# A change to a kernel

A Trainium2 kernel in raw Bass. Each change is traced through the code before it is run; then its result is given, and at the end why.

## The inputs

From the reference program:

~~~python
kernel_name = 'mk_audio_tower_d2_tok_audfeat768_r4_f1310f'
~~~

The reference program's inputs, by name, type and shape:

~~~text
x: float32 [16, 512, 192]
L0_tok_w_qkv: float32 [576, 192]
L0_tok_b_qkv: float32 [576]
L0_tok_w_proj: float32 [192, 192]
L0_tok_b_proj: float32 [192]
L0_attn_qkv_w: float32 [576, 192]
L0_attn_qkv_b: float32 [576]
L0_attn_qkv_B: float32 [576, 192]
L0_attn_proj_w: float32 [192, 192]
L0_attn_proj_b: float32 [192]
L0_attn_proj_B: float32 [192, 192]
L0_ffn_ln1_g: float32 [192]
L0_ffn_ln1_b: float32 [192]
L0_ffn_qkv_w: float32 [192, 576]
L0_ffn_proj_w: float32 [192, 192]
L0_ffn_proj_b: float32 [192]
L0_ffn_ln2_g: float32 [192]
L0_ffn_ln2_b: float32 [192]
L0_ffn_gate_w: float32 [192, 8]
L0_ffn_gate_b: float32 [8]
L0_ffn_w1: float32 [8, 192, 768]
L0_ffn_b1: float32 [8, 768]
L0_ffn_w2: float32 [8, 768, 192]
L0_ffn_b2: float32 [8, 192]
L1_attn_w_qkv: float32 [576, 192]
L1_attn_w_proj: float32 [192, 192]
L1_attn_b_proj: float32 [192]
L1_ffn_w1: float32 [768, 192]
L1_ffn_b1: float32 [768]
L1_ffn_w2: float32 [192, 768]
L1_ffn_b2: float32 [192]
~~~

## The kernel

This version passes the check below. Parts that the changes do not touch are left out, as marked.

~~~python
from contextlib import ExitStack
import numpy as np
import concourse.bass as bass
from concourse import mybir
from concourse.alu_op_type import AluOpType as ALU
ACT = mybir.ActivationFunctionType
F32 = mybir.dt.float32
BF16 = mybir.dt.bfloat16
I32 = mybir.dt.int32
U32 = mybir.dt.uint32
X = mybir.AxisListType.X
P = 128
B = 16
N_IN = 512
C = 192
HEADS = 12
HD = C // HEADS
STRIDE = 4
WINDOWS = 2
WQ = 64
HC = C // 2
GROUPS = 3
EXPERTS = 8
HIDDEN = 768
HT = HIDDEN // P
T = B * P
TG = 512
NG = T // TG
LN_EPS = 1e-5
SCALE = float(HD) ** -0.5
OT_REG = 0.1
SINKHORN_ITERS = 10
DIAG_VAL = 1000.0
Q_EPS = 1e-8
# ... lines 35 to 50 stand in the diff
    "a_pad": "tok_k",
    "a_q": "tok_pooled",
    "a_qT": "tok_v",
# ... lines 54 to 60 left out
    "a_zero": "tok0_pturned",
    "t_exp": "tok0_pT_a",
    "t_first": "tok0_pT_b",
# ... lines 64 to 86 stand in the diff
    ("at_w", HC, 2 * 3 * C), ("at_b", P, 3 * C), ("at_pw", HC, 2 * C), ("at_pb", P, C),
    ("ff_w", HC, 2 * 3 * C), ("ff_pw", HC, 2 * C), ("ff_pb", P, C), ("ln1_g", HC, 2), ("ln1_b", HC, 2),
    ("ln2_g", HC, 2), ("ln2_b", HC, 2), ("gate_w", HC, 2 * EXPERTS), ("gate_b", P, EXPERTS),
# ... lines 90 to 93 left out
OFFSET = {}
_at = 0
for _name, _rows, _cols in LAYOUT:
    OFFSET[_name] = (_at, _rows, _cols)
    _at += _cols
PACKED = _at
TOK_CONSTS = OFFSET["at_w"][0]
def build(nc, x, packed, w1, w2, out):
    with ExitStack() as ctx:
        def sb(name, shape, dt=F32):
            return ctx.enter_context(nc.sbuf_tensor(name, shape, dt))
        sems = {}
# ... lines 106 to 112 stand in the diff
                if part in group:
                    return stage + "_" * parts.index(group), group.index(part)
            return name, 0
        def after(name, n):
            return sem(name), n + B * shared(name)[1]
        def sem(name):
            name = shared(name)[0]
            if name not in sems:
                sems[name] = ctx.enter_context(nc.semaphore(name))
            return sems[name]
        ps = [ctx.enter_context(nc.psum_tensor(f"ps{s}", [P, 4, 512], F32)) for s in range(STREAMS)]
        consts = sb("consts", [P, PACKED])
        def const(name):
            at, rows, cols = OFFSET[name]
            return consts[0:rows, at:at + cols]
        def chunks(name):
            return const(name).rearrange("p (c n) -> p c n", c=2)
        ident = sb("ident", [P, P])
        identb = sb("identb", [P, P], BF16)
# ... lines 132 to 136 left out
        hs = sb("hs", [P, B, C])
        logits = sb("logits", [P, B, EXPERTS])
        cw = sb("cw", [P, B, EXPERTS])
        ARENA = 9984
        FFW_AT = STREAMS * ARENA
        FEAT_AT = FFW_AT + HT * T // 2
        X3_AT = FEAT_AT + 2 * T
        XQ_AT = X3_AT + B * C
        big = sb("big", [P, XQ_AT + T])
        arena = big[:, 0:FFW_AT].rearrange("p (s n) -> p s n", s=STREAMS)
        featT = big[0:HC, FEAT_AT:X3_AT].rearrange("p (c n) -> p c n", c=2)
        x3 = big[:, X3_AT:XQ_AT].rearrange("p (b c) -> p b c", b=B)
# ... lines 149 to 156 left out
        allstats = sb("allstats", [P, B, 6])
        meanvar = sb("meanvar", [P, B, 2])
        rstd = sb("rstd", [P, B])
        newton = sb("newton", [P, B])
        varp = sb("varp", [P, B])
# ... lines 162 to 171 left out
        bufs = []
        for s in range(STREAMS):
# ... lines 174 to 209 left out
            b.n2 = take(HEADS)
            b.stats12 = take(HEADS)
            b.maxdiag = take(HEADS, rows=HEADS)
            b.sv = take(HEADS)
# ... lines 214 to 219 stand in the diff
        HALF = HEADS // 2 * P
        def kernel32(i):
            at = i % SLOTS * SLOT
            return big[:, at:at + HEADS * P]
# ... lines 224 to 234 left out
        def l1_take(n, rows=P):
# ... lines 236 to 275 left out
        block = ctx.enter_context(nc.Block())
        def dve_stats(dve, part, s, n, keep):
            b = bufs[s]
            nc.vector.bn_stats(b.stats[:, 0:6], b.t1).then_inc(sem(f"{part}_stats"), 1)
            nc.vector.tensor_copy(keep, b.t1).then_inc(sem(f"{part}_kept"), 1)
            dve.wait_ge(*after(f"{part}_stats", n))
            nc.vector.tensor_scalar(allstats[:, bass.ds(n - 1, 1), :].rearrange("p o c -> p (o c)"),
                                    b.stats[:, 0:6], 1.0, None, ALU.mult).then_inc(sem(f"{part}_mv"), 1)
        def rsqrt_steps(y, v, t):
            yield lambda: nc.vector.tensor_scalar(y.bitcast(I32), v.bitcast(I32), -0.5, 1597463007.0,
                                                  ALU.mult, ALU.add)
            for _ in range(3):
                yield lambda: nc.vector.tensor_tensor(t, y, y, ALU.mult)
                yield lambda: nc.vector.scalar_tensor_tensor(out=t, in0=t, scalar=-0.5, in1=v, op0=ALU.mult,
# ... lines 290 to 376 stand in the diff
            for k in range(a):
                last = nc.vector.tensor_reduce(b.mx[:, k * g:(k + 1) * g], sc[:, k], X, ALU.max)
            last.then_inc(sem(f"{pre}_max"), 1)
            dve.wait_ge(*after(f"{pre}_max", n))
            p4 = b.p.rearrange("p (a g k) -> p a g k", a=a, g=g)
            for k in range(a):
                last = nc.vector.tensor_tensor(p4[:, k], sc[:, k],
                                               b.mx[:, k * g:(k + 1) * g].unsqueeze(2).to_broadcast([P, g, keys]),
                                               ALU.subtract)
            last.then_inc(sem(f"{pre}_shifted"), 1)
        def act_exp(act, pre, s, n):
            act.wait_ge(*after(f"{pre}_shifted", n))
            nc.scalar.activation(bufs[s].p, bufs[s].p, ACT.Exp, scale=SCALE).then_inc(sem(f"{pre}_probs"), 1)
        def pe_turn_probs(pe, pre, s, n):
            pe.wait_ge(*after(f"{pre}_probs", n))
            for k in range(HEADS):
                last = nc.tensor.transpose(ps[s][:, k // 4, (k % 4) * P:(k % 4 + 1) * P],
                                           bufs[s].p[:, k * P:(k + 1) * P], ident[:, :])
            last.then_inc(sem(f"{pre}_pturned"), 1)
        def act_probs(act, pre, s, n):
            act.wait_ge(*after(f"{pre}_pturned", n))
            nc.scalar.activation(bufs[s].pT[:, 0:8 * P],
                                 ps[s][:, 0:2, :].rearrange("p b n -> p (b n)"),
                                 ACT.Copy).then_inc(sem(f"{pre}_pT_a"), 1)
# ... lines 401 to 425 stand in the diff
            o = ps[s][:, 3, at:at + HEADS * (HD + 1)].rearrange("p (h d) -> p h d", h=HEADS)
            nc.vector.reciprocal(b.rec[:, :], o[:, :, HD]).then_inc(sem(f"{pre}_rec"), 1)
            dve.wait_ge(*after(f"{pre}_rec", n))
            nc.vector.tensor_tensor(b.on.rearrange("p (h d) -> p h d", h=HEADS), o[:, :, 0:HD],
                                    b.rec.unsqueeze(2).to_broadcast([P, HEADS, HD]),
                                    ALU.mult).then_inc(sem(f"{pre}_on"), 1)
        def pe_project(pe, pre, s, n, w):
            pe.wait_ge(*after(f"{pre}_onT", n))
            for c in range(2):
                last = nc.tensor.matmul(ps[s][:, 2, 0:C], bufs[s].onT[:, c, :], w[:, c, :],
                                        start=(c == 0), stop=(c == 1))
            last.then_inc(sem(f"{pre}_proj"), 1)
        def pairs(eng, head, pair):
            head(1)
            with eng.Fori(0, B - 3, STREAMS) as i:
                pair(i + 1, i + 3)
            pair(B - 1, None)
        def both(step, n0, *args):
            for s in range(STREAMS):
                step(s, n0 + s, *args)
        @block.sync
        def _(sp):
# ... lines 448 to 504 left out
        def _(pool):
# ... lines 506 to 512 left out
            for k in range(3):
                nc.gpsimd.affine_select(out=pick[:, :, :], in_=pick[:, :, :], compare_op=ALU.not_equal, fill=1.0,
                                        base=-k, pattern=[[-4, HEADS], [0, P]],
                                        channel_multiplier=1).then_inc(sem("pick_ready"), 1)
                pool.wait_ge(sem("pick_ready"), k + 1)
            for m, fill in ((ident, 1.0), (identb, 1.0), (diag_one, float(np.exp(SCALE) - 1.0))):
                nc.gpsimd.affine_select(out=m[:, :], in_=m[:, :], compare_op=ALU.not_equal, fill=fill, base=0,
                                        pattern=[[-1, P]], channel_multiplier=1).then_inc(sem("masks_ready"), 1)
# ... lines 521 to 526 stand in the diff
            nc.gpsimd.memset(big[:, 14336:14336 + B * HEADS * 32], 0.0).then_inc(sem("a_zero"), 1)
            nc.gpsimd.memset(l1_vx[:, :, :, HD:HD + 1].rearrange("p b h o -> p (b h) o"), 1.0).then_inc(sem("a_ones"), 1)
            def kernel_lo(i):
                pool.wait_ge(*after("t_exp", i + 1))
                nc.gpsimd.tensor_tensor(kernel_part(i, 1), kernel32(i), kernel_part(i, 0),
                                        ALU.subtract).then_inc(sem("t_klo"), 1)
# ... lines 533 to 548 left out
        def act_turned_all(act, pre, dst, gain=None, bias=None):
            for t in range(0, B, 2):
                act.wait_ge(sem(f"{pre}_xturned"), t + 2)
                bank = ps[t // 8][0:HC, t % 8 // 2, :].rearrange("p (t c n) -> p c t n", t=2, c=2)
                for c in range(2):
                    to = dst[:, c, t * P:(t + 2) * P].rearrange("p (t n) -> p t n", t=2)
# ... lines 555 to 587 left out
        def _(pe):
# ... lines 589 to 602 left out
                last.then_inc(sem(f"tok_{'qk'[part]}"), 1)
# ... lines 604 to 666 left out
            def tok_pair(old, new):
# ... lines 668 to 673 left out
                both(lambda s, n: pe_turn(pe, "tok_on", "tok_oturned", s, n, bufs[s].on, 3), old)
                both(lambda s, n: pe_project(pe, "tok", s, n, tok_pw), old)
                if new is not None:
                    both(tok_k, new)
# ... lines 678 to 703 stand in the diff
                for c in range(2):
                    last = nc.tensor.matmul(ps[0][:, 0, t * EXPERTS:(t + 1) * EXPERTS],
                                            feat32[:, c, t * P:(t + 1) * P], chunks("gate_w")[:, c, :],
# ... lines 707 to 801 left out
                last.then_inc(sem("t_sums"), 1)
# ... lines 803 to 810 left out
                last.then_inc(sem("t_uturned"), 1)
# ... lines 812 to 821 left out
                        last.then_inc(sem("t_urows"), 1)
# ... lines 823 to 825 left out
                    sem("t_maxturned"), 1)
# ... lines 827 to 829 left out
                                 start=True, stop=True).then_inc(sem("t_maxspread"), 1)
# ... lines 831 to 848 left out
                    last.then_inc(sem("t_pv"), 1)
# ... lines 850 to 854 left out
                last.then_inc(sem("t_oturned"), 1)
# ... lines 856 to 861 left out
                last.then_inc(sem("t_proj"), 1)
# ... lines 863 to 960 left out
        def _(act):
            loaded(act)
            def tok_kT(s, n):
                act.wait_ge(*after("tok_turned", n))
                nc.scalar.activation(bufs[s].kT.rearrange("p g t n -> p (g t n)"),
                                     ps[s][:, 0:3, :].rearrange("p b n -> p (b n)"),
                                     ACT.Copy).then_inc(sem("tok_kT"), 1)
            def tok_head(n):
                both(tok_kT, n)
            def tok_pair(old, new):
                for half in range(2):
                    both(lambda s, n: act_exp(act, f"tok{half}", s, n), old)
                    both(lambda s, n: act_probs(act, f"tok{half}", s, n), old)
                both(lambda s, n: act_turned(act, "tok_oturned", "tok_onT", s, n, bufs[s].onT, 3), old)
# ... lines 975 to 997 stand in the diff
            def split_weights(k, n):
                act.wait_ge(sem(f"moe_w1_{k}"), (n - (1 + k)) * 8 + 16)
                act.wait_ge(sem(f"moe_w2_{k}"), (n - (1 + k)) * 8 + 16)
                nc.scalar.activation(w1_parts[k][0], ew1[k], ACT.Copy)
                nc.scalar.activation(w2_parts[k][0], ew2[k], ACT.Copy).then_inc(sem("moe_w_hi"), 1)
            split_weights(0, 1)
            act.wait_ge(sem("moe_gap"), 1)
            nc.scalar.activation(gw[:, :, 1:2], gw[:, :, 3:4], ACT.Exp).then_inc(sem("moe_gapexp"), 1)
            act.wait_ge(sem("moe_cwturned"), 1)
            nc.scalar.activation(cwT, ps[1][0:EXPERTS, :, :].rearrange("p b n -> p (b n)"),
                                 ACT.Copy).then_inc(sem("moe_cwT"), 1)
            act.wait_ge(sem("moe_start"), 1)
            def expert(e, k, more):
# ... lines 1011 to 1013 left out
                for g in range(NG):
                    act.wait_ge(sem("moe_out"), e * B + k * B + g * 4 + 4)
                    for m in range(HT):
                        at = g * HT + m + 1
                        act.wait_ge(sem("moe_hidden"), e * (NG * HT) + k * NG * HT + at)
                        bias = b1cur[:, k, m:m + 1]
                        nc.scalar.activation(he_hi[g % 2][:, m, :], ps[0][:, (at - 1) % 4, :], ACT.Gelu, bias=bias)
                        act.wait_ge(sem("moe_he_lo"), e * (NG * HT) + k * NG * HT + at)
                        nc.scalar.activation(he[:, m, :], ps[0][:, (at - 1) % 4, :], ACT.Gelu,
                                             bias=bias).then_inc(sem("moe_gelu"), 1)
# ... lines 1024 to 1060 left out
                                     ps[1][0:4 * HEADS, 2, 0:P].bitcast(BF16), ACT.Copy).then_inc(sem("t_uT"), 1)
# ... lines 1062 to 1067 left out
                last.then_inc(sem("t_probs"), 1)
# ... lines 1069 to 1071 left out
                                     ACT.Copy).then_inc(sem("t_onT"), 1)
# ... lines 1073 to 1086 left out
            for g in range(NG):
                for m in range(HT):
                    k = g * HT + m
                    act.wait_ge(sem("q_up"), k + 1)
                    nc.scalar.activation(gelu_out[:, m, g * TG:(g + 1) * TG], ps[k % 8 // 4][:, k % 4, :],
                                         ACT.Gelu, bias=const("q_b1")[:, m:m + 1],
                                         scale=small[:, 48 + m:49 + m]).then_inc(sem("q_gelu"), 1)
        @block.vector
        def _(dve):
            for s in range(STREAMS):
                nc.vector.memset(bufs[s].qk_pad, 0.0).then_inc(sem("pads_ready"), 1)
                nc.vector.memset(bufs[s].v_ext, 1.0).then_inc(sem("pads_ready"), 1)
# ... lines 1099 to 1101 left out
            def link(ins):
                chain[0] += 1
                ins.then_inc(sem("dve_chain"), 1)
# ... lines 1105 to 1115 stand in the diff
                q4 = ps[s][:, 0:2, :].rearrange("p b n -> p (b n)").rearrange("p (t n) -> p n t", t=STRIDE)
                nc.vector.tensor_reduce(bufs[s].xn, q4[:, 0:C, :], X, ALU.max).then_inc(sem("tok_pooled"), 1)
            def tok_qk_pad(s, n):
# ... lines 1119 to 1171 left out
            def rstd_all(part):
                dve.wait_ge(*after(f"{part}_mv", B))
                for t in range(B):
                    ins = nc.vector.bn_aggr(meanvar[:, t, :], allstats[:, t, :])
                link(ins)
                link(nc.vector.tensor_scalar(varp[:, :], meanvar[:, :, 1], LN_EPS, None, ALU.add))
                for step in rsqrt_steps(rstd[:, :], varp[:, :], newton[:, :]):
# ... lines 1179 to 1221 stand in the diff
                    nc.vector.tensor_scalar(x3[:, t, :], src[:, t, :], meanvar[:, t, 0:1], rstd[:, t:t + 1],
                                            ALU.subtract, ALU.mult).then_inc(sem(f"{pre}_xn"), 1)
            normalize_all("gate", x3)
            dve.wait_ge(sem("gate_logits"), 1)
            nc.vector.tensor_tensor(logits[:, :, :], ps[0][:, 0, 0:B * EXPERTS].rearrange("p (b e) -> p b e", b=B),
                                    const("gate_b").unsqueeze(1).to_broadcast([P, B, EXPERTS]), ALU.add).then_inc(
                                        sem("gate_logits_kept"), 1)
            dve.wait_ge(sem("gate_logits_kept"), 1)
            dve.wait_ge(sem("ff_sum"), B)
            for t in range(B):
                ins = nc.vector.max(top8[:, t, :], logits[:, t, :])
            link(ins)
            for t in range(B):
                ins = nc.vector.max_index(idx8[:, t, :], top8[:, t, :], logits[:, t, :])
# ... lines 1236 to 1329 left out
                    nc.vector.reciprocal(l1_v[g % 4], s).then_inc(sem("t_x"), 1)
# ... lines 1331 to 1337 left out
                    nc.vector.tensor_tensor(parts[:, :, 2], rest, parts[:, :, 1], ALU.subtract).then_inc(sem("t_x"), 1)
                else:
                    nc.vector.tensor_tensor(parts[:, :, 1], x, parts[:, :, 0], ALU.subtract).then_inc(sem("t_x"), 1)
# ... lines 1341 to 1352 left out
                nc.vector.tensor_tensor(row_maxes, row_maxes, l1_v[g % 4], ALU.mult).then_inc(sem("t_rowmax"), 1)
# ... lines 1354 to 1358 left out
                                        ALU.mult, ALU.mult).then_inc(sem("t_maxdiag"), 1)
# ... lines 1360 to 1364 left out
                                        ALU.mult).then_inc(sem("t_z"), 1)
# ... lines 1366 to 1371 left out
                                        ALU.mult).then_inc(sem("t_on"), 1)
# ... lines 1373 to 1377 left out
                                        ALU.add).then_inc(sem("t_out"), 1)
# ... lines 1379 to 1554 left out
    for name, (at, n, cols) in OFFSET.items():
# ... lines 1556 to 1567 left out
~~~

## The check

Each version is built for the chip and then run in the instruction-level simulator with its race detector on. The run must end, and the outputs must be finite and agree with the reference within bounds. A version can fail by a data race, a semaphore race, a deadlock, NaN or inf, wrong values, a read of memory that it has not written, or a refusal by the build. The simulator fills memory that was never written with NaN and refuses most reads of bytes that still belong to an earlier tile.

## Change 1, to the kernel above

~~~diff
--- before.py
+++ after.py
@@ -35,16 +35,8 @@
 ROUND = 12582912.0
 STREAMS = 2
 SHARED = {
-    **{k: [("n0", "n1", "n3", "n5")] for k in ("stats", "kept")},
+    **{k: [("n0", "n5")] for k in ("stats", "kept")},
     "mv": [("n0", "n1", "n2", "n3", "n4", "n5")],
-    **{k: [("at", "ff")] for k in ("xn", "xturned", "xT")},
-    **{k: [("at", "ff")] for k in ("qkv", "pad", "qkturned", "qkT")},
-    **{k: [("tok1", "at", "ff")] for k in ("scores", "max", "shifted", "pturned")},
-    **{k: [("at", "ff")] for k in ("pT_hi", "pT_lo")},
-    "vhi": [("at", "ff")],
-    "probs": [("tok1", "at", "ff")],
-    **{k: [("tok", "at", "ff")] for k in ("pv", "rec", "on", "oturned", "onT", "proj")},
-    **{k: [("at", "ff")] for k in ("biased", "h")},
 }
 REUSED = {
     "a_ones": "tok_q",
@@ -64,23 +56,23 @@
     "t_gram": "tok0_pv",
     "t_klo": "tok1_pT_a",
     "t_ku": "tok1_pT_b",
-    "t_maxdiag": "ff_qkv",
-    "t_maxspread": "ff_pad",
-    "t_maxturned": "ff_qkturned",
-    "t_on": "ff_qkT",
-    "t_onT": "ff_pT_hi",
-    "t_oturned": "ff_pT_lo",
-    "t_out": "ff_xn",
-    "t_probs": "ff_vhi",
-    "t_proj": "ff_probs",
-    "t_pv": "ff_pv",
-    "t_rowmax": "ff_rec",
-    "t_sums": "ff_on",
-    "t_uT": "ff_oturned",
-    "t_urows": "ff_proj",
-    "t_uturned": "ff_biased",
-    "t_x": "ff_h",
-    "t_z": "ff_scores",
+    "t_maxdiag": "f_qk",
+    "t_maxspread": "f_v",
+    "t_maxturned": "f_vmade",
+    "t_on": "f_qkT",
+    "t_onT": "f_mT",
+    "t_oturned": "f_mturned",
+    "t_out": "f_xn",
+    "t_probs": "f_p",
+    "t_proj": "f_t",
+    "t_pv": "f_pv",
+    "t_rowmax": "f_s",
+    "t_sums": "f_on",
+    "t_uT": "f_oturned",
+    "t_urows": "f_proj",
+    "t_uturned": "f_max",
+    "t_x": "f_xT",
+    "t_z": "f_xturned",
 }
 LAYOUT = [
     ("tok_w", HC, 2 * 3 * C), ("tok_b", P, 3 * C), ("tok_pw", HC, 2 * C), ("tok_pb", P, C),
@@ -106,7 +98,7 @@
         def shared(name):
             if name in REUSED:
                 older, before = shared(REUSED[name])
-                return older, before + 1
+                return older, before + (2 if older.startswith("f_") else 1)
             part, _, stage = name.partition("_")
             parts = SHARED.get(stage, ())
             for group in parts:
@@ -214,6 +206,46 @@
             b.length = take(HEADS)
             assert used[0] <= ARENA, used
             bufs.append(b)
+        U = 2 * B
+        BLOCK = 4
+        TB = BLOCK * P
+        f_used = [0]
+        def f_take(n, rows=P):
+            at = f_used[0]
+            f_used[0] += n
+            assert f_used[0] <= FFW_AT
+            return big[0:rows, at:at + n]
+        f_xT = [f_take(2 * TB, HC + 1).rearrange("p (c n) -> p c n", c=2) for _ in range(2)]
+        f_q = [[f_take(2 * TB, HC).rearrange("p (c n) -> p c n", c=2) for _ in range(2)] for _ in range(2)]
+        f_k = [f_take(2 * TB, HC).rearrange("p (c n) -> p c n", c=2) for _ in range(2)]
+        f_ve = [f_take(HEADS * (HD + 1)).rearrange("p (h d) -> p h d", h=HEADS) for _ in range(8)]
+        f_pT = [f_take(HEADS * P) for _ in range(2)]
+        f_xn = [f_take(C) for _ in range(2)]
+        f_on = f_take(C)
+        f_onT = f_take(2 * P, HC + 1).rearrange("p (c n) -> p c n", c=2)
+        f_rec = f_take(HEADS)
+        f_mx = [f_take(HEADS // 2).bitcast(BF16) for _ in range(2)]
+        f_mT = [f_take(P // 2, HEADS).bitcast(BF16) for _ in range(2)]
+        f_pick = big[0:HEADS, FEAT_AT:FEAT_AT + HEADS * P // 2].bitcast(BF16).rearrange("p (h n) -> p h n", h=HEADS)
+        f_even, f_odd, f_zero = (big[0:HC, FEAT_AT + HEADS * P // 2 + k:FEAT_AT + HEADS * P // 2 + k + 1]
+                                 for k in range(3))
+        def f_head(k):
+            return k % 4 // 2 * (HEADS // 2) + k // 4 * 2 + k % 2
+        def f_weights(name):
+            at, _, cols = OFFSET[name]
+            return consts[0:HC + 1, at:at + cols].rearrange("p (c n) -> p c n", c=2)
+        def f_stage(u):
+            return ("at", "ff")[u // B]
+        def f_rows(u, c):
+            return slice(0, HC + 1 if c == 0 and u < B else HC)
+        def f_xturn_out(w):
+            if w < 8:
+                return ps[1 - w // 4][0:HC, w % 4, 0:2 * P]
+            return ps[1][0:HC, 3, 2 * P:4 * P]
+        def f_qk_bank(g):
+            return ps[0][0:HC, (3, 0, 1, 2)[g] if g < 4 else 3, :]
+        def f_v_out(w):
+            return ps[1][:, w, 0:C] if w < 4 else ps[0][:, 3, 0:C]
         L1_GROUPS = B // 2
         SLOTS = 8
         SLOT = 2 * HEADS * P
@@ -290,87 +322,19 @@
                                                              op1=ALU.mult)
                 yield lambda: nc.vector.scalar_tensor_tensor(out=y, in0=t, scalar=1.5, in1=y, op0=ALU.add,
                                                              op1=ALU.mult)
-        def dve_normalize(dve, pre, s, n, src, dst):
-            nc.vector.tensor_scalar(dst, src, meanvar[:, bass.ds(n - 1, 1), 0:1].rearrange("p o c -> p (o c)"),
-                                    rstd[:, bass.ds(n - 1, 1)], ALU.subtract, ALU.mult).then_inc(
-                                        sem(f"{pre}_xn"), 1)
         def pe_turn(pe, wait, done, s, n, src, bank, at=0):
             pe.wait_ge(*after(wait, n))
             for c in range(2):
                 last = nc.tensor.transpose(ps[s][0:HC, bank, at + c * P:at + (c + 1) * P],
                                            src[:, c * HC:(c + 1) * HC], ident[:, :])
             last.then_inc(sem(done), 1)
-        def act_turned(act, wait, done, s, n, dst, bank, gain=None, bias=None, at=0):
+        def act_turned(act, wait, done, s, n, dst, bank):
             act.wait_ge(*after(wait, n))
-            if gain is None:
-                nc.scalar.activation(dst, ps[s][0:HC, bank, at:at + 2 * P].rearrange("p (c n) -> p c n", c=2),
-                                     ACT.Copy).then_inc(sem(done), 1)
-                return
-            for c in range(2):
-                last = nc.scalar.activation(dst[:, c, :], ps[s][0:HC, bank, c * P:(c + 1) * P], ACT.Identity,
-                                            bias=bias[:, c:c + 1], scale=gain[:, c:c + 1])
-            last.then_inc(sem(done), 1)
-        def at_pe_qkv(pe, pre, s, n, w):
-            pe.wait_ge(*after(f"{pre}_xT", n))
-            xT = bufs[s].xT
-            for c in range(2):
-                nc.tensor.matmul(ps[s][:, 0, 0:2 * C], xT[:, c, 0:P], w[:, c, 0:2 * C],
-                                 start=(c == 0), stop=(c == 1))
-            for c in range(2):
-                last = nc.tensor.matmul(ps[s][:, 1, 0:C], xT[:, c, 0:P], w[:, c, 2 * C:3 * C],
-                                        start=(c == 0), stop=(c == 1))
-            last.then_inc(sem(f"{pre}_qkv"), 1)
-        def dve_split_v(dve, pre, s, n):
-            b = bufs[s]
-            nc.vector.tensor_copy(b.v_hi, b.v_ext[:, 0:HEADS, :]).then_inc(sem(f"{pre}_vhi"), 1)
-            dve.wait_ge(*after(f"{pre}_vhi", n))
-            nc.vector.tensor_tensor(b.v_lo, b.v_ext[:, 0:HEADS, :], b.v_hi, ALU.subtract)
-        def at_dve_qkv(dve, pre, s, n, bias):
-            b = bufs[s]
-            dve.wait_ge(*after(f"{pre}_qkv", n))
-            qk = ps[s][:, 0, 0:2 * C].rearrange("p (h d) -> p h d", d=HD)
-            v = ps[s][:, 1, 0:C].rearrange("p (h d) -> p h d", d=HD)
-            if bias is None:
-                nc.vector.tensor_copy(b.qk_pad[:, 0:2 * HEADS, 0:HD], qk)
-                last = nc.vector.tensor_copy(b.v_ext[:, 0:HEADS, 0:HD], v)
-            else:
-                bv = bias.rearrange("p (h d) -> p h d", d=HD)
-                nc.vector.tensor_tensor(b.qk_pad[:, 0:2 * HEADS, 0:HD], qk, bv[:, 0:2 * HEADS, :], ALU.add)
-                last = nc.vector.tensor_tensor(b.v_ext[:, 0:HEADS, 0:HD], v, bv[:, 2 * HEADS:, :], ALU.add)
-            last.then_inc(sem(f"{pre}_pad"), 1)
-            dve.wait_ge(*after(f"{pre}_pad", n))
-            dve_split_v(dve, pre, s, n)
-        def at_pe_turn_qk(pe, pre, s, n):
-            pe.wait_ge(*after(f"{pre}_pad", n))
-            b = bufs[s]
-            for g in range(2 * GROUPS):
-                last = nc.tensor.transpose(ps[s][:, g // 4, (g % 4) * P:(g % 4 + 1) * P],
-                                           b.qk_pad[:, 4 * g:4 * g + 4, :], ident[:, :])
-            last.then_inc(sem(f"{pre}_qkturned"), 1)
-        def at_act_qk(act, pre, s, n):
-            b = bufs[s]
-            act.wait_ge(*after(f"{pre}_qkturned", n))
-            flat = ps[s][:, 0:2, :].rearrange("p b n -> p (b n)")
-            nc.scalar.activation(b.kT[:, :, 0, :], flat[:, GROUPS * P:2 * GROUPS * P].rearrange(
-                "p (g n) -> p g n", g=GROUPS), ACT.Copy)
-            nc.scalar.activation(b.qT, flat[:, 0:GROUPS * P].rearrange("p (g n) -> p g n", g=GROUPS),
-                                 ACT.Copy).then_inc(sem(f"{pre}_qkT"), 1)
-        HEAD_ORDER = [g * 4 + j for g in range(GROUPS) for j in range(4)]
-        SUMS = 400
-        BANK_ORDER = (0, 2, 3, 1)
+            nc.scalar.activation(dst, ps[s][0:HC, bank, 0:2 * P].rearrange("p (c n) -> p c n", c=2),
+                                 ACT.Copy).then_inc(sem(done), 1)
         TOK_PV = 300
         def place(h):
             return (h % 4) * GROUPS + h // 4
-        def score_view(s):
-            return ps[s][:, :, 0:GROUPS * P].rearrange("p j (g k) -> p j g k", g=GROUPS)
-        def at_pe_scores(pe, pre, s, n):
-            b = bufs[s]
-            pe.wait_ge(*after(f"{pre}_qkT", n))
-            for h in HEAD_ORDER:
-                g, r = h // 4, 32 * (h % 4)
-                last = nc.tensor.matmul(ps[s][:, h % 4, g * P:(g + 1) * P], b.qT[r:r + HD, g, :],
-                                        b.kT[r:r + HD, g, 0, :], start=True, stop=True)
-            last.then_inc(sem(f"{pre}_scores"), 1)
         def dve_softmax_shift(dve, wait, pre, s, n, sc, a, g, keys):
             b = bufs[s]
             dve.wait_ge(*after(wait, n))
@@ -401,25 +365,6 @@
         def dve_probs(dve, pre, s, n):
             dve.wait_ge(*after(f"{pre}_pturned", n))
             nc.vector.tensor_copy(bufs[s].pT[:, 8 * P:12 * P], ps[s][:, 2, :]).then_inc(sem(f"{pre}_pT_b"), 1)
-        def at_act_probs(act, pre, s, n):
-            act.wait_ge(*after(f"{pre}_pturned", n))
-            nc.scalar.activation(bufs[s].pT_hi, ps[s][:, 0:3, :].rearrange("p b n -> p (b n)"),
-                                 ACT.Copy).then_inc(sem(f"{pre}_pT_hi"), 1)
-        def at_dve_probs(dve, pre, s, n):
-            dve.wait_ge(*after(f"{pre}_pT_hi", n))
-            nc.vector.tensor_tensor(bufs[s].pT_lo, ps[s][:, 0:3, :].rearrange("p b n -> p (b n)"),
-                                    bufs[s].pT_hi, ALU.subtract).then_inc(sem(f"{pre}_pT_lo"), 1)
-        def at_pe_pv(pe, pre, s, n):
-            b = bufs[s]
-            pe.wait_ge(*after(f"{pre}_pT_lo", n))
-            for h in range(HEADS):
-                for part in (b.pT_hi, b.pT_lo):
-                    for v in (b.v_hi, b.v_lo):
-                        last = nc.tensor.matmul(ps[s][:, 3, h * (HD + 1):(h + 1) * (HD + 1)],
-                                                part[:, place(h) * P:(place(h) + 1) * P], v[:, h, :],
-                                                start=(part is b.pT_hi and v is b.v_hi),
-                                                stop=(part is b.pT_lo and v is b.v_lo))
-            last.then_inc(sem(f"{pre}_pv"), 1)
         def dve_softmax_norm(dve, pre, s, n, at=0):
             b = bufs[s]
             dve.wait_ge(*after(f"{pre}_pv", n))
@@ -521,6 +466,16 @@
             nc.gpsimd.affine_select(out=diag_off[:, :, :], in_=diag_off[:, :, :], compare_op=ALU.not_equal,
                                     fill=-DIAG_VAL, base=0, pattern=[[0, GROUPS], [-1, P]],
                                     channel_multiplier=1).then_inc(sem("masks_ready"), 1)
+            nc.gpsimd.memset(f_pick, 0.0).then_inc(sem("f_ready"), 1)
+            nc.gpsimd.memset(f_even, 0.0).then_inc(sem("f_ready"), 1)
+            nc.gpsimd.memset(f_zero, 0.0).then_inc(sem("f_ready"), 1)
+            pool.wait_ge(sem("f_ready"), 3)
+            nc.gpsimd.affine_select(out=f_pick, in_=f_pick, compare_op=ALU.not_equal, fill=-1.0, base=0,
+                                    pattern=[[-1, HEADS], [0, P]], channel_multiplier=1).then_inc(sem("f_ready"), 1)
+            for r in range(GROUPS):
+                nc.gpsimd.memset(f_even[32 * r:32 * r + HD, :], 1.0).then_inc(sem("f_ready"), 1)
+            pool.wait_ge(sem("f_ready"), 7)
+            nc.gpsimd.tensor_scalar(f_odd, f_even, -1.0, 1.0, ALU.mult, ALU.add).then_inc(sem("f_ready"), 1)
             nc.gpsimd.iota(iota8[:, :], pattern=[[1, EXPERTS]], base=0, channel_multiplier=0,
                            allow_small_or_imprecise_dtypes=True).then_inc(sem("masks_ready"), 1)
             pool.wait_ge(sem("moe_done"), 1)
@@ -678,26 +633,121 @@
                     both(tok_v, new)
                     both(tok_turn_k, new)
             pairs(pe, tok_head, tok_pair)
+            def f_turn_x(w):
+                pe.wait_ge(sem("f_xn"), w + 1)
+                for c in range(2):
+                    last = nc.tensor.transpose(f_xturn_out(w)[:, c * P:(c + 1) * P],
+                                               f_xn[w % 2][:, c * HC:(c + 1) * HC], ident[:, :])
+                last.then_inc(sem("f_xturned"), 1)
+            def f_qk_piece(g):
+                block, part, co = g // 4, g % 4 // 2, g % 2
+                pe.wait_ge(sem("f_xT"), min(4 * block + 4 if g > 3 else 8, U))
+                if g > 4:
+                    pe.wait_ge(sem("f_v"), g)
+                w = f_weights(f_stage(4 * block) + "_w")
+                for c in range(2):
+                    rows = f_rows(4 * block, c)
+                    last = nc.tensor.matmul(f_qk_bank(g), w[rows, c, part * C + co * HC:part * C + (co + 1) * HC],
+                                            f_xT[block % 2][rows, c, :], start=(c == 0), stop=(c == 1))
+                last.then_inc(sem("f_qk"), 1)
+            def f_v_product(w):
+                pe.wait_ge(sem("f_xT"), 4 * (w // 4) + 4)
+                if w > 3:
+                    pe.wait_ge(sem("f_qkT"), min(w + 1, U))
+                wv = f_weights(f_stage(w) + "_w")
+                for c in range(2):
+                    rows = f_rows(w, c)
+                    last = nc.tensor.matmul(f_v_out(w), f_xT[w // 4 % 2][rows, c, w % 4 * P:(w % 4 + 1) * P],
+                                            wv[rows, c, 2 * C:3 * C], start=(c == 0), stop=(c == 1))
+                last.then_inc(sem("f_vmade"), 1)
+            def f_operands(u, k):
+                r, co, par = k // 4, k % 4 // 2, k % 2
+                rows, cols = slice(32 * r, 32 * r + 32), slice(u % 4 * P, (u % 4 + 1) * P)
+                return f_q[u // 4 % 2][par][rows, co, cols], f_k[u // 4 % 2][rows, co, cols]
+            def f_scores(u):
+                pe.wait_ge(sem("f_qkT"), 4 * (u // 4) + 4)
+                for slot in range(4):
+                    for r in range(GROUPS):
+                        q, k = f_operands(u, 4 * r + slot)
+                        last = nc.tensor.matmul(ps[0][:, r, slot * P:(slot + 1) * P], q, k, start=True, stop=True)
+                last.then_inc(sem("f_s"), 1)
+            def f_turn_max(u):
+                pe.wait_ge(sem("f_max"), u + 1)
+                nc.tensor.transpose(ps[0][0:HEADS, 0, 0:P // 2].bitcast(BF16), f_mx[u % 2],
+                                    identb[:, :]).then_inc(sem("f_mturned"), 1)
+            def f_turned_scores(u):
+                pe.wait_ge(sem("f_mT"), u + 1)
+                if u > 0:
+                    pe.wait_ge(sem("f_p"), u)
+                if u > 1:
+                    pe.wait_ge(sem("f_out"), u - 1)
+                for slot in range(4):
+                    cols = slice(slot * P, (slot + 1) * P)
+                    for r in range(GROUPS):
+                        nc.tensor.matmul(ps[1][:, r, cols], f_pick[:, 4 * r + slot, :], f_mT[u % 2],
+                                         start=True, stop=False, skip_group_check=True)
+                    for r in range(GROUPS):
+                        q, k = f_operands(u, 4 * r + slot)
+                        last = nc.tensor.matmul(ps[1][:, r, cols], k, q, start=False, stop=True,
+                                                skip_group_check=True)
+                last.then_inc(sem("f_t"), 1)
+            def f_pv(u):
+                pe.wait_ge(sem("f_p"), u + 1)
+                pe.wait_ge(sem("f_v"), u + 1)
+                if u > 0:
+                    pe.wait_ge(sem("f_onT"), u)
+                pe.wait_ge(sem("f_xT"), min(u + 9, U))
+                for k in range(HEADS):
+                    h = f_head(k)
+                    for w in range(2):
+                        at = k * P + w * WQ
+                        last = nc.tensor.matmul(ps[1][w * WQ:(w + 1) * WQ, 3, h * (HD + 1):(h + 1) * (HD + 1)],
+                                                f_pT[u % 2][:, at:at + WQ], f_ve[u % 8][:, h, :],
+                                                start=True, stop=True)
+                last.then_inc(sem("f_pv"), 1)
+            def f_turn_o(u):
+                pe.wait_ge(sem("f_on"), u + 1)
+                for c in range(2):
+                    last = nc.tensor.transpose(ps[1][0:HC, 3, c * P:(c + 1) * P], f_on[:, c * HC:(c + 1) * HC],
+                                               ident[:, :])
+                last.then_inc(sem("f_oturned"), 1)
+            def f_project(u):
+                pe.wait_ge(sem("f_onT"), u + 1)
+                pe.wait_ge(sem("f_p"), min(u + 2, U))
+                w = f_weights(f_stage(u) + "_pw")
+                for c in range(2):
+                    rows = slice(0, HC + 1 - c)
+                    last = nc.tensor.matmul(ps[1][:, 0, 0:C], f_onT[rows, c, :], w[rows, c, :],
+                                            start=(c == 0), stop=(c == 1))
+                last.then_inc(sem("f_proj"), 1)
             pe.wait_ge(sem("consts_loaded"), 16)
-            for pre, w, pw in (("at", chunks("at_w"), chunks("at_pw")), ("ff", chunks("ff_w"), chunks("ff_pw"))):
-                def at_head(n):
-                    both(lambda s, n: pe_turn(pe, f"{pre}_xn", f"{pre}_xturned", s, n, bufs[s].xn, 0), n)
-                    both(lambda s, n: at_pe_qkv(pe, pre, s, n, w), n)
-                    both(lambda s, n: at_pe_turn_qk(pe, pre, s, n), n)
-                def at_pair(old, new):
-                    both(lambda s, n: at_pe_scores(pe, pre, s, n), old)
-                    both(lambda s, n: pe_turn_probs(pe, pre, s, n), old)
-                    both(lambda s, n: at_pe_pv(pe, pre, s, n), old)
-                    if new is not None:
-                        both(lambda s, n: pe_turn(pe, f"{pre}_xn", f"{pre}_xturned", s, n, bufs[s].xn, 0), new)
-                    both(lambda s, n: pe_turn(pe, f"{pre}_on", f"{pre}_oturned", s, n, bufs[s].on, 3), old)
-                    for s in range(STREAMS):
-                        if new is not None:
-                            at_pe_qkv(pe, pre, s, new + s, w)
-                        pe_project(pe, pre, s, old + s, pw)
-                    if new is not None:
-                        both(lambda s, n: at_pe_turn_qk(pe, pre, s, n), new)
-                pairs(pe, at_head, at_pair)
+            pe.wait_ge(sem("f_ready"), 8)
+            pe.wait_ge(sem("f_bias_rows"), 5)
+            for w in range(8):
+                f_turn_x(w)
+            for w in range(4):
+                f_v_product(w)
+            for g in range(4):
+                f_qk_piece(g)
+            for u in range(-1, U + 1):
+                if u + 1 < U:
+                    f_scores(u + 1)
+                if u + 5 < U:
+                    f_qk_piece(u + 5)
+                if 0 < u:
+                    f_project(u - 1)
+                if u + 1 < U:
+                    f_turn_max(u + 1)
+                if 0 <= u < U:
+                    f_pv(u)
+                if u + 1 < U:
+                    f_turned_scores(u + 1)
+                if 0 <= u < U:
+                    f_turn_o(u)
+                if u + 5 < U:
+                    f_v_product(u + 5)
+                if u + 9 < U:
+                    f_turn_x(u + 9)
             pe_turn_all(pe, "gate")
             pe.wait_ge(sem("gate_feat"), B // 2)
             for t in range(B):
@@ -975,23 +1025,55 @@
                 if new is not None:
                     both(tok_kT, new)
             pairs(act, tok_head, tok_pair)
+            def f_x_out(w):
+                act.wait_ge(sem("f_xturned"), w + 1)
+                to, at = f_xT[w // 4 % 2][0:HC, :, w % 4 * P:(w % 4 + 1) * P], f_xturn_out(w)
+                if w < B:
+                    nc.scalar.activation(to, at.rearrange("p (c n) -> p c n", c=2), ACT.Copy).then_inc(sem("f_xT"), 1)
+                    return
+                for c in range(2):
+                    last = nc.scalar.activation(to[:, c, :], at[:, c * P:(c + 1) * P], ACT.Identity,
+                                                bias=const("ln1_b")[:, c:c + 1], scale=const("ln1_g")[:, c:c + 1])
+                last.then_inc(sem("f_xT"), 1)
+            def f_qk_out(g):
+                block, part, co = g // 4, g % 4 // 2, g % 2
+                act.wait_ge(sem("f_qk"), g + 1)
+                if part == 0:
+                    for par, mask in enumerate((f_even, f_odd)):
+                        last = nc.scalar.activation(f_q[block % 2][par][:, co, :], f_qk_bank(g), ACT.Identity,
+                                                    bias=f_zero, scale=mask)
+                else:
+                    last = nc.scalar.activation(f_k[block % 2][:, co, :], f_qk_bank(g), ACT.Copy)
+                last.then_inc(sem("f_qkT"), 1)
+            def f_max_out(u):
+                act.wait_ge(sem("f_mturned"), u + 1)
+                nc.scalar.activation(f_mT[u % 2], ps[0][0:HEADS, 0, 0:P // 2].bitcast(BF16),
+                                     ACT.Copy).then_inc(sem("f_mT"), 1)
+            def f_exp(u):
+                act.wait_ge(sem("f_t"), u + 1)
+                nc.scalar.activation(f_pT[u % 2], ps[1][:, 0:3, :].rearrange("p b n -> p (b n)"), ACT.Exp,
+                                     scale=SCALE).then_inc(sem("f_p"), 1)
+            def f_o_out(u):
+                act.wait_ge(sem("f_oturned"), u + 1)
+                act.wait_ge(sem("f_xturned"), min(u + 10, U))
+                nc.scalar.activation(f_onT[0:HC, :, :], ps[1][0:HC, 3, 0:2 * P].rearrange("p (c n) -> p c n", c=2),
+                                     ACT.Copy).then_inc(sem("f_onT"), 1)
             act.wait_ge(sem("consts_loaded"), 16)
-            for pre in ("at", "ff"):
-                gain, bias = (const("ln1_g"), const("ln1_b")) if pre == "ff" else (None, None)
-                def at_xT(s, n):
-                    act_turned(act, f"{pre}_xturned", f"{pre}_xT", s, n, bufs[s].xT[:, :, 0:P], 0, gain, bias)
-                def at_head(n):
-                    both(at_xT, n)
-                    both(lambda s, n: at_act_qk(act, pre, s, n), n)
-                def at_pair(old, new):
-                    both(lambda s, n: act_exp(act, pre, s, n), old)
-                    both(lambda s, n: at_act_probs(act, pre, s, n), old)
-                    if new is not None:
-                        both(at_xT, new)
-                    both(lambda s, n: act_turned(act, f"{pre}_oturned", f"{pre}_onT", s, n, bufs[s].onT, 3), old)
-                    if new is not None:
-                        both(lambda s, n: at_act_qk(act, pre, s, n), new)
-                pairs(act, at_head, at_pair)
+            act.wait_ge(sem("f_ready"), 8)
+            for w in range(8):
+                f_x_out(w)
+            for g in range(4):
+                f_qk_out(g)
+            for u in range(-1, U + 1):
+                if 0 < u:
+                    f_o_out(u - 1)
+                if 0 <= u and u + 8 < U:
+                    f_x_out(u + 8)
+                if u + 1 < U:
+                    if u + 5 < U:
+                        f_qk_out(u + 5)
+                    f_max_out(u + 1)
+                    f_exp(u + 1)
             act_turned_all(act, "gate", feat32, const("ln2_g"), const("ln2_b"))
             act.wait_ge(sem("gate_feat"), B // 2)
             nc.scalar.activation(feat_hi, feat32, ACT.Copy).then_inc(sem("gate_feat_hi"), 1)
@@ -1105,11 +1187,6 @@
                 dve.wait_ge(sem("dve_chain"), chain[0])
             def row(n, src=None):
                 return (hs if src is None else src)[:, bass.ds(n - 1, 1), :].rearrange("p o c -> p (o c)")
-            def residual(pre, s, n, h, bias, bank=2):
-                dve.wait_ge(*after(f"{pre}_proj", n))
-                nc.vector.tensor_tensor(bufs[s].t1, ps[s][:, bank, 0:C], bias, ALU.add).then_inc(sem(f"{pre}_biased"), 1)
-                dve.wait_ge(*after(f"{pre}_biased", n))
-                nc.vector.tensor_tensor(bufs[s].t1, h, bufs[s].t1, ALU.add).then_inc(sem(f"{pre}_h"), 1)
             tok_b = const("tok_b")
             def tok_pool(s, n):
                 dve.wait_ge(*after("tok_q", n))
@@ -1179,43 +1256,88 @@
                     link(step())
             dve.wait_ge(sem("consts_loaded"), 16)
             rstd_all("n0")
-            def at_pairs(pre, src, qkv_bias, finish):
-                def take_x(s, n):
-                    dve_normalize(dve, pre, s, n, row(n, src), bufs[s].xn)
-                def head(n):
-                    both(take_x, n)
-                    both(lambda s, n: at_dve_qkv(dve, pre, s, n, qkv_bias), n)
-                def pair(old, new):
-                    both(lambda s, n: dve_softmax_shift(dve, f"{pre}_scores", pre, s, n, score_view(s),
-                                                        4, GROUPS, P), old)
-                    if new is not None:
-                        both(take_x, new)
-                    both(lambda s, n: at_dve_probs(dve, pre, s, n), old)
-                    both(lambda s, n: dve_softmax_norm(dve, pre, s, n), old)
-                    for s in range(STREAMS):
-                        finish(s, old + s)
-                        if new is not None:
-                            at_dve_qkv(dve, pre, s, new + s, qkv_bias)
-                pairs(dve, head, pair)
-            def at_out(s, n):
-                residual("at", s, n, row(n), const("at_pb"))
-                dve.wait_ge(*after("at_h", n))
-                dve_stats(dve, "n1", s, n, row(n))
-            at_pairs("at", hs, const("at_b"), at_out)
-            rstd_all("n1")
-            for t in range(B):
-                nc.vector.tensor_scalar(x3[:, t, :], hs[:, t, :], meanvar[:, t, 0:1], rstd[:, t:t + 1],
-                                        ALU.subtract, ALU.mult).then_inc(sem("ff_x3"), 1)
-            for t in range(B):
-                dve.wait_ge(sem("ff_x3"), t + 1)
-                nc.vector.bn_stats(allstats[:, t, :], x3[:, t, :]).then_inc(sem("n2_mv"), 1)
-            rstd_all("n2")
-            def ff_out(s, n):
-                residual("ff", s, n, row(n, x3), const("ff_pb"))
-                dve.wait_ge(*after("ff_h", n))
-                dve_stats(dve, "n3", s, n, row(n, x3))
-                nc.vector.tensor_tensor(row(n), row(n), bufs[s].t1, ALU.add).then_inc(sem("ff_sum"), 1)
-            at_pairs("ff", x3, None, ff_out)
+            for name, row_of, cols in (("at_w", "at_b", 3 * C), ("at_pw", "at_pb", C), ("ff_pw", "ff_pb", C)):
+                nc.vector.tensor_copy(f_weights(name)[HC:HC + 1, 0, 0:cols], const(row_of)[HC:HC + 1, 0:cols]).then_inc(
+                    sem("f_bias_rows"), 1)
+            for k in range(2):
+                nc.vector.memset(f_xT[k][HC:HC + 1, 0, :], 1.0)
+            nc.vector.memset(f_onT[HC:HC + 1, 0, :], 1.0).then_inc(sem("f_bias_rows"), 1)
+            for k in range(8):
+                last = nc.vector.memset(f_ve[k][:, :, HD:HD + 1], 1.0)
+            last.then_inc(sem("f_bias_rows"), 1)
+            stats_taken = [B]
+            def f_stats(t, src):
+                nc.vector.bn_stats(allstats[:, t, :], src).then_inc(sem("n1_mv"), 1)
+                stats_taken[0] += 1
+            def f_rstd(block):
+                rows = slice(4 * block, 4 * block + 4)
+                dve.wait_ge(sem("n1_mv"), stats_taken[0])
+                for t in range(4 * block, 4 * block + 4):
+                    ins = nc.vector.bn_aggr(meanvar[:, t, :], allstats[:, t, :])
+                link(ins)
+                link(nc.vector.tensor_scalar(varp[:, rows], meanvar[:, rows, 1], LN_EPS, None, ALU.add))
+                for step in rsqrt_steps(rstd[:, rows], varp[:, rows], newton[:, rows]):
+                    link(step())
+            def f_take_x(w):
+                t = w % B
+                if w > 1:
+                    dve.wait_ge(sem("f_xturned"), w - 1)
+                nc.vector.tensor_scalar(f_xn[w % 2], (hs if w < B else x3)[:, t, :], meanvar[:, t, 0:1],
+                                        rstd[:, t:t + 1], ALU.subtract, ALU.mult).then_inc(sem("f_xn"), 1)
+            def f_take_v(w):
+                dve.wait_ge(sem("f_vmade"), w + 1)
+                nc.vector.tensor_copy(f_ve[w % 8][:, :, 0:HD], f_v_out(w).rearrange("p (h d) -> p h d", d=HD)).then_inc(
+                    sem("f_v"), 1)
+            def f_row_max(u):
+                dve.wait_ge(sem("f_s"), u + 1)
+                nc.vector.tensor_reduce(f_mx[u % 2], ps[0][:, 0:3, :].rearrange("p b n -> p (b n)").rearrange(
+                    "p (k n) -> p k n", n=P), X, ALU.max).then_inc(sem("f_max"), 1)
+            def f_normalize(u):
+                dve.wait_ge(sem("f_pv"), u + 1)
+                o = ps[1][:, 3, 0:HEADS * (HD + 1)].rearrange("p (h d) -> p h d", h=HEADS)
+                link(nc.vector.reciprocal(f_rec, o[:, :, HD]))
+                nc.vector.tensor_tensor(f_on.rearrange("p (h d) -> p h d", h=HEADS), o[:, :, 0:HD],
+                                        f_rec.unsqueeze(2).to_broadcast([P, HEADS, HD]), ALU.mult).then_inc(
+                                            sem("f_on"), 1)
+            def f_residual(u):
+                t = u % B
+                row = (hs if u < B else x3)[:, t, :]
+                dve.wait_ge(sem("f_proj"), u + 1)
+                nc.vector.tensor_tensor(row, ps[1][:, 0, 0:C], row, ALU.add).then_inc(sem("f_out"), 1)
+                dve.wait_ge(sem("f_out"), u + 1)
+                f_stats(t, row)
+                if u >= B:
+                    nc.vector.tensor_tensor(hs[:, t, :], hs[:, t, :], row, ALU.add).then_inc(sem("ff_sum"), 1)
+            def f_between(u):
+                block, step = (u - 4) // 4, u % 4
+                if u < 4 or block >= BLOCK:
+                    return
+                if step in (0, 2):
+                    f_rstd(block)
+                if step == 1:
+                    for t in range(4 * block, 4 * block + 4):
+                        ins = nc.vector.tensor_scalar(x3[:, t, :], hs[:, t, :], meanvar[:, t, 0:1], rstd[:, t:t + 1],
+                                                      ALU.subtract, ALU.mult)
+                    link(ins)
+                    for t in range(4 * block, 4 * block + 4):
+                        f_stats(t, x3[:, t, :])
+            for w in range(8):
+                f_take_x(w)
+            for w in range(4):
+                f_take_v(w)
+            f_take_x(8)
+            for u in range(-1, U + 1):
+                if u + 1 < U:
+                    f_row_max(u + 1)
+                if 0 < u:
+                    f_residual(u - 1)
+                f_between(u)
+                if 0 <= u < U:
+                    f_normalize(u)
+                if u + 10 < U:
+                    f_take_x(u + 10)
+                if u + 5 < U:
+                    f_take_v(u + 5)
             rstd_all("n3")
             def normalize_all(pre, src):
                 for t in range(B):
~~~

### Trace

1. The hunks, in order.
- `SHARED`: the at/ff groups go; `mv` keeps n0 to n5.
- `REUSED`: seventeen `t_*` names move onto `f_*` semaphores.
- `shared`: the offset is 2 for an `f_` base.
- New `f_*` buffers lie in the arena of `big`; `f_pick`, `f_even`, `f_odd`, `f_zero` lie at `FEAT_AT`; bank helpers are added.
- Old at/ff helpers are removed; `act_turned` is trimmed.
- Pool: fills the masks and increments `f_ready`.
- PE: a pipeline over u = -1..32 on `ps[0]` and `ps[1]`.
- ACT: the `f_x_out`, `f_qk_out`, `f_max_out`, `f_exp`, `f_o_out` copies.
- DVE: `residual` is removed; bias rows, statistics and the softmax tail are added.

2. Offsets. Each reused `f_` semaphore counts U = 32 = 2·B: `f_qk` gets g = 0..3 and 4..31, `f_xT` gets w = 0..7 and 8..31. The offset of 2 fits. `n1_mv` resolves to `"mv"` with index 1. It starts at 16 from n0, and `f_stats` adds 16 + 16 + 16, giving 64. `after("n3_mv", B)` is 16 + 3·16 = 64, which matches.

3. Space. 2048 (`f_xT`) + 4096 (`f_q`) + 2048 (`f_k`) + 8·204 + 3072 + 384 + 192 + 256 + 12 + 12 + 128 = 13880 floats, under `FFW_AT` = 19968.

4. `f_ready`. Three memsets, then 1 + 3 increments make 7, and `f_odd` makes 8. Both pool waits name a full count. `f_bias_rows` gets 3 + 1 + 1 = 5, and PE waits for 5. The ones rows of `f_xT` carry no increment and lean on the FIFO vector queue ahead of the `f_onT` memset. Row 96 of `f_xT[.][:,0,:]` is read only for u < B, and the memset writes it.

5. Removed waits. The old loops waited on `*_xn`, `*_qkv`, `*_pad`, `*_scores`, `*_pv`, `*_proj` and `*_h`; their producers go with them. `ff_sum` still gets 16 increments, from `f_residual` with u ≥ B. `ff_x3` and `n2_mv` lose both sides in the printed lines.

6. Prologue deadlock? `f_take_x(w)` waits for `f_xturned` ≥ w-1, and PE supplies it. `f_v_product(0)` writes `ps[1]` bank 0 after `f_xT` ≥ 4, so the copies of w = 0..3 out of `ps[1]` are done. `f_qk_piece(0)` waits for `f_xT` ≥ 8 before touching `ps[0]`. No cycle.

7. `ps[0]` bank 3 in the loop. Trip u = -1 runs `f_qk_piece(4)`, then `f_v_product(4)` after `f_qkT` ≥ 5. Trip 0 runs `f_qk_piece(5)` after `f_v` ≥ 5, which is `f_take_v(4)`. Was `f_qk_out(0)` finished before `f_qk_piece(4)`? `f_scores(0)` waited for `f_qkT` ≥ 4 first. At w = 31 the wait is `f_qkT` ≥ 32, reached by g = 31. The bank alternates under waits.

8. `ps[0]` banks 0 to 2. `f_scores(u+1)` follows `f_turned_scores(u)`, which waited for `f_mT` ≥ u+1. That implies `f_max_out(u)` and `f_row_max(u)` are done. `f_turn_max` overwrites bank 0 after `f_max` ≥ u+1. Its bf16 output has 128 contiguous elements from column 0, an even aligned run as the Trainium skill, PSUM page, requires.

9. `ps[1]` banks 0 to 2. `f_turned_scores(0)` has no wait on `f_v`: are `f_take_v(0..2)` done? They precede `f_row_max(0)` on the vector queue, and the chain `f_max` → `f_mT` follows. For later u, `f_p` ≥ u covers `f_exp(u-1)`, and `f_out` ≥ u-1 covers `f_residual(u-2)`, the reader of the projection issued in the same trip. `f_project(u)` waits for `f_p` ≥ u+2. Flags: each slot's `start=True` clears the bits of bank r, then `k, q` accumulates on the same columns; earlier slots are complete, so only bits are lost.

10. In the loop, `ps[1]` bank 3 holds three tenants: `f_pv` in columns 0..203, `f_turn_o` in 0..255, and `f_xturn_out(w)` for w ≥ 8 in 256..511. The PSUM page guards by bank and quadrant, not by address.
- `f_pv(u)` waits for `f_onT` ≥ u and `f_xT` ≥ u+9, so both ACT readers are done.
- `f_turn_o(u)` waits for `f_on` ≥ u+1, so DVE is done.
- `f_turn_x(u+9)` comes after `f_turn_o(u)` in the same trip, with no wait on `f_onT`. Can ACT read columns 0..255 while PE writes 256..511? `f_o_out(u)` waits for `f_xturned` ≥ u+10, which is exactly `f_turn_x(u+9)`. At u = 0 that is w = 9, count 10. At u = 22 it is 32. This line removes the collision.
- `f_turn_x(8)` at u = -1 against `f_take_v(3)`: it waits for `f_xn` ≥ 9, and `f_take_x(8)` follows `f_take_v(3)`.

11. A cycle in step 10? `f_turn_x(u+9)` needs `f_take_x(u+9)` from DVE trip u-1, whose last wait is `f_vmade` from PE trip u-1. `f_project(u-1)` needs `f_o_out(u-1)`, first in ACT trip u, and `f_p` ≥ u+1 from ACT trip u-1. `f_pv(u)` needs `f_x_out(u+8)`, second in ACT trip u. Every wait points to earlier work.

12. SBUF rotation. `f_x_out(8)` overwrites `f_xT[0]` columns of tile 0, after `f_turn_x(8)`, which follows the block 0 readers on PE. `f_x_out(12)` in trip 4 overwrites block 1, last read by g = 7 and w = 7 in trip 2. `f_qk_out(8)` in trip 3 overwrites `f_q[0]`; its last reader `f_turned_scores(3)` was issued in trip 2, before `f_qk_piece(8)`. The matmuls complete in program order, as the TensorE page states. `f_qk_piece(8)` needs `f_xT` ≥ 12, from ACT trip 3, issued before `f_qk_out(8)`. `f_ve[w % 8]` is rewritten at trip w-5, and `f_pv(w-8)` ran three trips earlier.

13. Statistics timing. Block 0: `f_residual(3)` runs in trip 4, then `f_rstd(0)`; `x3` is made in trip 5, the second rstd in trip 6, and `f_take_x(16)` follows in trip 6. Block 3 runs at u = 16..18, with `f_take_x(28)` at 18. Do these overwrite n0 values still needed? `f_take_x(15)` runs in trip 5, and rows 12..15 change at trip 16. `f_residual(16)` rewrites `allstats` row 0 long after its use. The read of `hs` in the `ff_sum` add follows waits on `f_out`.

14. Values. Row group r of chunk `co` holds two heads of 16 channels, so the head is co·6 + 2r + par. `f_head(k)` gives that for k = 4r + 2co + par. The masked q zeroes the other head. `f_pick[k]` is -1 on row k, so the product subtracts `mT[k, q]` per query column; its bf16 rounding cancels through the ones column. The two halves `w` in `f_pv` split the queries and sum over all 128 keys. `ff` uses no qkv bias, and row 96 is skipped.

15. Arena handover. The `f_` buffers alias the tok buffers. DVE writes follow `rstd_all("n0")`, which waits for all 16 n0 statistics; ACT and PE writes hang on `f_xn`. Any other users of `big` at `FEAT_AT` before the gate stage are in lines left out.

16. Weighing. No printed line leaves a bank or buffer without an order, and counts agree. The riskiest new access is `f_turn_x(u+9)` writing `ps[1]` bank 3 beside the read in `f_o_out`, closed by `act.wait_ge(sem("f_xturned"), min(u + 10, U))`. The remaining exposure is a race in the many transitive orders. The forecast is a pass.

Verdict before the run: it passes the check (chance of passing: 66 in 100).

### Result

The version failed with a data race.

~~~text
PsumBankConflict: PSUM bank conflict (core 0): PE WRITE(ps1) and the earlier PE WRITE(ps1) both use PSUM bank 5, partitions 0-31, and nothing orders them: the earlier instruction is PE instruction #2273 and engine PE is only synchronized with PE instructions through #2271. PSUM collision: two Tensor Engine matmuls from different row tiles (stationary operands at SBUF partitions 0 and 32, tiling mode 32x128) write the same PSUM bank quadrant (partitions 0-127 and 0-127) without ordering. The PE array runs different row tiles of one tiling mode concurrently; on trn2 this is NRT error 1004 (PSUM_COLLISION) at 4 or more fp32 columns per matmul and silently wrong sums at 1-2 columns.
Prior Instruction I-927 :  PE Matmult out=[dt.float32@ps1_set+512:[[2048, 128], [1, 128]]] in=[dt.bfloat16@big_set+27504:[[70656, 12], [1, 128]], dt.bfloat16@big_set+52736:[[70656, 12], [1, 128]]] start_tensor_calc=True stop_tensor_calc=False tile_size=(32, 128) tile_position=(0, 0) 
Current Instruction I-930 :  PE Matmult out=[dt.float32@ps1_set+512:[[2048, 128], [1, 128]]] in=[dt.float32@big_set+1132544:[[35328, 32], [1, 128]], dt.float32@big_set+1136640:[[35328, 32], [1, 128]]] start_tensor_calc=False stop_tensor_calc=True tile_size=(32, 128) tile_position=(32, 0) 
~~~

## Trying a fix

The message names two matmuls of `f_turned_scores` in PSUM bank 5, which is `ps[1]` bank 1, so r = 1. The prior one, I-927, multiplies the 12-row bf16 `f_pick` by `f_mT` at tile position (0, 0). The current one, I-930, multiplies the 32-row fp32 `k`, `q` at (32, 0). They write the same columns, and no wait separates them. Step 9 checked only the flags. The added pick matmul keeps its operands at partition 0 for every r, so r = 1 and r = 2 both mix row tiles; the next slot's pick repeats the mix in the other direction. The repair must give bank r a single row tile. Placing each group's four maxima and its pick rows at partition 32r does so without semaphore waits inside the accumulation. `f_scores` already keeps bank r on row tile r.

~~~diff
--- before.py
+++ after.py
@@ -226,6 +226,6 @@
         f_rec = f_take(HEADS)
         f_mx = [f_take(HEADS // 2).bitcast(BF16) for _ in range(2)]
-        f_mT = [f_take(P // 2, HEADS).bitcast(BF16) for _ in range(2)]
-        f_pick = big[0:HEADS, FEAT_AT:FEAT_AT + HEADS * P // 2].bitcast(BF16).rearrange("p (h n) -> p h n", h=HEADS)
+        f_mT = [f_take(P // 2, HC).bitcast(BF16) for _ in range(2)]
+        f_pick = big[0:HC, FEAT_AT:FEAT_AT + 2 * P].bitcast(BF16).rearrange("p (h n) -> p h n", h=4)
         f_even, f_odd, f_zero = (big[0:HC, FEAT_AT + HEADS * P // 2 + k:FEAT_AT + HEADS * P // 2 + k + 1]
                                  for k in range(3))
@@ -471,9 +471,11 @@
             nc.gpsimd.memset(f_zero, 0.0).then_inc(sem("f_ready"), 1)
             pool.wait_ge(sem("f_ready"), 3)
-            nc.gpsimd.affine_select(out=f_pick, in_=f_pick, compare_op=ALU.not_equal, fill=-1.0, base=0,
-                                    pattern=[[-1, HEADS], [0, P]], channel_multiplier=1).then_inc(sem("f_ready"), 1)
+            for r in range(GROUPS):
+                nc.gpsimd.affine_select(out=f_pick, in_=f_pick, compare_op=ALU.not_equal, fill=-1.0, base=-32 * r,
+                                        pattern=[[-1, 4], [0, P]], channel_multiplier=1).then_inc(sem("f_ready"), 1)
+                pool.wait_ge(sem("f_ready"), 4 + r)
             for r in range(GROUPS):
                 nc.gpsimd.memset(f_even[32 * r:32 * r + HD, :], 1.0).then_inc(sem("f_ready"), 1)
-            pool.wait_ge(sem("f_ready"), 7)
+            pool.wait_ge(sem("f_ready"), 9)
             nc.gpsimd.tensor_scalar(f_odd, f_even, -1.0, 1.0, ALU.mult, ALU.add).then_inc(sem("f_ready"), 1)
             nc.gpsimd.iota(iota8[:, :], pattern=[[1, EXPERTS]], base=0, channel_multiplier=0,
@@ -674,6 +676,8 @@
             def f_turn_max(u):
                 pe.wait_ge(sem("f_max"), u + 1)
-                nc.tensor.transpose(ps[0][0:HEADS, 0, 0:P // 2].bitcast(BF16), f_mx[u % 2],
-                                    identb[:, :]).then_inc(sem("f_mturned"), 1)
+                for r in range(GROUPS):
+                    last = nc.tensor.transpose(ps[0][32 * r:32 * r + 4, 0, 0:P // 2].bitcast(BF16),
+                                               f_mx[u % 2][:, 4 * r:4 * r + 4], identb[:, :])
+                last.then_inc(sem("f_mturned"), 1)
             def f_turned_scores(u):
                 pe.wait_ge(sem("f_mT"), u + 1)
@@ -685,5 +689,6 @@
                     cols = slice(slot * P, (slot + 1) * P)
                     for r in range(GROUPS):
-                        nc.tensor.matmul(ps[1][:, r, cols], f_pick[:, 4 * r + slot, :], f_mT[u % 2],
+                        rows = slice(32 * r, 32 * r + 4)
+                        nc.tensor.matmul(ps[1][:, r, cols], f_pick[rows, slot, :], f_mT[u % 2][rows, :],
                                          start=True, stop=False, skip_group_check=True)
                     for r in range(GROUPS):
@@ -722,5 +727,5 @@
                 last.then_inc(sem("f_proj"), 1)
             pe.wait_ge(sem("consts_loaded"), 16)
-            pe.wait_ge(sem("f_ready"), 8)
+            pe.wait_ge(sem("f_ready"), 10)
             pe.wait_ge(sem("f_bias_rows"), 5)
             for w in range(8):
@@ -1048,6 +1053,8 @@
             def f_max_out(u):
                 act.wait_ge(sem("f_mturned"), u + 1)
-                nc.scalar.activation(f_mT[u % 2], ps[0][0:HEADS, 0, 0:P // 2].bitcast(BF16),
-                                     ACT.Copy).then_inc(sem("f_mT"), 1)
+                for r in range(GROUPS):
+                    rows = slice(32 * r, 32 * r + 4)
+                    last = nc.scalar.activation(f_mT[u % 2][rows, :], ps[0][rows, 0, 0:P // 2].bitcast(BF16), ACT.Copy)
+                last.then_inc(sem("f_mT"), 1)
             def f_exp(u):
                 act.wait_ge(sem("f_t"), u + 1)
@@ -1060,5 +1067,5 @@
                                      ACT.Copy).then_inc(sem("f_onT"), 1)
             act.wait_ge(sem("consts_loaded"), 16)
-            act.wait_ge(sem("f_ready"), 8)
+            act.wait_ge(sem("f_ready"), 10)
             for w in range(8):
                 f_x_out(w)
~~~

Both matmuls into `ps[1]` bank r now start at partition 32r, so bank r has one row tile and queue order suffices. `f_ready` becomes 3 + 3 + 3 + 1 = 10, and all its waits follow. The arena total is unchanged. New risks are the three transposes into partition starts 0, 32 and 64, the taller `f_pick` rows at `FEAT_AT` beside left-out users, and another hazard that the first message hid later in the pipeline. A pass is more likely than not. Chance of passing: 72 in 100.

The patched version passed the check.

The run confirms that the program passes with one row tile per pair; it was not run on a chip. The patch cures the fault, adds no wait between the matmuls and keeps the pipeline. It gives up the single transpose and single copy per trip, which become three each. The placement of `f_pick` and `f_mT` was tested only together. "Step 9 checked only the flags" is false: that step also checked the waits on `f_p` and `f_out`. "The repair must give bank r a single row tile" is too strict: a semaphore wait between the matmuls of different row tiles would order them too.

## Why change 1 failed

The rule that decides the case is in the Trainium skill, PSUM page: different row tiles of one tiling mode may run at once and must not write one bank without synchronization. The page measures error 1004 from 4 fp32 columns up; these matmuls write 128, so a chip is exposed too (not run there). Before the change, `at_pe_scores` kept bank `h % 4` with rows `32 * (h % 4)`, one row tile per bank.

The trace in hindsight. Step 9 assumed that two TensorE writes to one bank are safe in queue order and never asked which row tile each uses. The printed shapes showed it: `f_pick = big[0:HEADS, ...]` and `f_take(P // 2, HEADS)` start at partition 0, while `f_operands` slices rows from `32 * r`. The PSUM page, cited in steps 8 and 10, warns of this pair.

Step 16 is therefore false: "No printed line leaves a bank or buffer without an order". Completion in program order, cited in step 12, does not exclude overlap. The counts of steps 2 and 3 (64, 13880) recount correctly. The patched version leaves that space total as it was, because a taller `f_mT` takes no more columns.

To carry over. Where matmuls that each use only a row tile of the PE array write one PSUM bank, list the tile size and the start partition of each one's operands. Two different row tiles of one tiling mode on the same bank and quadrant need a wait or an explicit drain between them, or operands moved to the same row tile, or an output moved to another bank or quadrant; queue order is not enough.
